# A change to a kernel

A Trainium2 kernel in raw Bass. Each change is traced through the code before it is run; then its result is given, and at the end why.

## The inputs

The reference program's inputs, by name, type and shape:

~~~text
x: float32 [4, 512, 512]
ctx_1024: float32 [4, 512, 256]
L0_attn_w_atten: float32 [1536, 512]
L0_attn_w_proj: float32 [512, 512]
L0_xattn_Wq: float32 [128, 256]
L0_xattn_bq: float32 [128]
L0_xattn_Wk: float32 [128, 256]
L0_xattn_bk: float32 [128]
L0_ffn_W_router: float32 [512, 8]
L0_ffn_We_gate: float32 [8, 512, 352]
L0_ffn_We_up: float32 [8, 512, 352]
L0_ffn_We_down: float32 [8, 352, 512]
L0_ffn_Ws_gate: float32 [512, 704]
L0_ffn_Ws_up: float32 [512, 704]
L0_ffn_Ws_down: float32 [704, 512]
~~~

## The kernel

This version passes the check below. Parts that the changes do not touch are left out, as marked.

~~~python
from contextlib import ExitStack
import numpy as np
import concourse.bass as bass
from concourse import mybir
P = 128
F32 = mybir.dt.float32
F32R = mybir.dt.float32r
I32 = mybir.dt.int32
ALU = mybir.AluOpType
ACT = mybir.ActivationFunctionType
AX_X = mybir.AxisListType.X
BATCHES, TOKENS, DIM = 4, 512, 512
CTX = 256
HEADS, HDIM = 16, 32
EXPERTS, EDIM = 8, 352
SHARED = 2
SLOTS = EXPERTS + SHARED
TT = TOKENS // P
TILES = BATCHES * TT
CC = DIM // P
GROUPS = HEADS * HDIM // P
GH = P // HDIM
STEPS = GROUPS * TT
BT = 256
BA = BT // P
BLOCKS = BATCHES * TOKENS // BT
ROUTED_BLOCKS = 2 * BLOCKS + EXPERTS - 1
SLOT_COLS = (ROUTED_BLOCKS + 1) * BA
GU_SIZE, D_SIZE = SLOTS * 2 * DIM * EDIM, SLOTS * EDIM * DIM
EXP_LAG, DIVIDE_LAG, TURN_LAG, WEIGH_LAG = 1, 2, 3, 4
HCHUNKS = [(f * P, min(P, EDIM - f * P)) for f in range((EDIM + P - 1) // P)]
NF = len(HCHUNKS)
EPS = 1e-5
SCALE = float(HDIM) ** -0.5
MASKED = -1e30
LOWEST = -3e38
def build(nc, x, ctxT, waT, wpT, wqT, wkT, bq, bk, wr, we, cosT, sinT, out):
    with ExitStack() as stack:
        def sb(name, shape, dt=F32):
            return stack.enter_context(nc.sbuf_tensor(name, shape, dt))
        def sem(name):
            return stack.enter_context(nc.semaphore(name))
# ... lines 43 to 48 left out
        xn3_d = nc.dram_tensor("xn3_d", [BATCHES * TOKENS, DIM], F32).ap()
        token_d = nc.dram_tensor("token_d", [SLOT_COLS * P, 1], I32).ap()
        y_d = nc.dram_tensor("y_d", [(ROUTED_BLOCKS + 1) * BT, DIM], F32).ap()
        attention = stack.enter_context(ExitStack())
        def sb(name, shape, dt=F32):
            return attention.enter_context(nc.sbuf_tensor(name, shape, dt))
# ... lines 55 to 101 left out
        def sb(name, shape, dt=F32):
            return stack.enter_context(nc.sbuf_tensor(name, shape, dt))
# ... lines 104 to 144 left out
        before = sb("before", [P, TILES + 1, EXPERTS])
# ... lines 146 to 157 left out
        ps = stack.enter_context(nc.psum_tensor("ps", [P, 8, 512], F32))
        S_BANK, T_BANK, O_BANK, QK_BANK, X_BANK = 0, 2, 4, 5, 6
        PROJ_BANKS = (S_BANK, S_BANK + 1, X_BANK, X_BANK + 1)
        NEXT_BANK = QK_BANK
        V_BANKS = (O_BANK, T_BANK, T_BANK + 1, O_BANK)
        XT_BANK, Y_BANK, COUNT_BANK = 3, 5, 7
        VALUES = {3 * t + at: (t, chunks) for t in range(TT) for at, chunks in enumerate(((0, 1), (2,), (3,)))}
        VALUE_COPIES = {3 * t + 3: t for t in range(TT)}
        QK_PLACES = {0: (0, (0, 1)), 1: (0, (2, 3)), 3: (1, (0, 1)), 4: (1, (2, 3))}
        ROPE_PLACES = {2: (0, (0,)), 4: (0, (1,)), 5: (1, (0,)), 7: (1, (1,))}
        CTX_QK = {1: 0, 2: 1}
        LN2_TURNS = {4: (0,), 5: (1,), 7: (2,), 8: (3,)}
        ENERGIES = {10: (0,), 11: (1,), 20: (2,), 21: (3,)}
        E_MAX, E_EXP, E_DIVIDE, E_TURN, E_COPY = 1, 2, 4, 5, 7
        MIXES = {28 + TT * t + c: (t, c) for t in range(TT) for c in range(TT)}
        MIX_ADDS = {28 + TT * t + TT: (t,) for t in range(TT)}
        LN2_SCALES = {0: 0, 1: 1, 2: 2, 3: 3}
        LN3_STATS = {33: 0, 37: 1, 41: 2, 45: 3}
        LN3_VARIANCE = 46
        LN3_SCALES = {48: 0, 49: 1, 50: 2, 51: 3}
        LN3_TURNS = {50: (0,), 51: (1,), 53: (2,), 54: (3,)}
        ROUTES = {56 + t: t for t in range(TT)}
        ROUTE, END_ROUTE = 64, 60
        CROSS_PLACES = END_ROUTE + 2
        NEXT_STATS = {22: (0, 1), 23: (2, 3)}
        NEXT_VARIANCE = 24
        NEXT_SCALES = {26: 0, 27: 1, 29: 2, 30: 3}
        NEXT_TURNS = {40: 0, 42: 1, 44: 2, 46: 3}
        NEXT_QK = 48
        PROJECTIONS = {64 + (GROUPS - 1) * t + g: (t, g) for t in range(TT) for g in range(GROUPS - 1)}
        SPLIT_PLACES = (56, 60, 64, 68, 72, 76)
        EARLY_BLOCKS, EARLY_PERIOD = 5, 7
        EARLY_GU = {1: 0, 2: 1, 3: 2}
        EARLY_TURN = 4
        EARLY_Y = {7: 0, 8: 1}
        EARLY_PLACES = (EARLY_BLOCKS - 1) * EARLY_PERIOD + 10
        COUNT_PLACE = CROSS_PLACES // 2
        def early(place, steps):
            for j in range(EARLY_BLOCKS):
                if place - j * EARLY_PERIOD in steps:
                    yield j, steps[place - j * EARLY_PERIOD]
        def later(steps, by):
            return {place + by: value for place, value in steps.items()}
        def second_ln(b):
            return b * 3 - 1
        def next_ln(b):
            return 1 if isinstance(b, int) and b == 0 else b * 3
        def third_ln(b, last):
            return b * 3 if last else b * 3 + 1
        def route_place(p):
            return END_ROUTE if isinstance(p, int) and p == BATCHES - 1 else ROUTE
        END_LN = 3 * BATCHES - 2
        def queries_keys(place, b, last, table):
            group, at = divmod(place, STEPS)
            if at in table and group + 1 < GROUPS:
                yield (b, group + 1) + table[at]
            if place - NEXT_QK in table and not last:
                yield (b + 1, 0) + table[place - NEXT_QK]
        x_loaded = sem("x_loaded")
        wa_loaded = sem("wa_loaded")
        tables_loaded = sem("tables_loaded")
        w_loaded = sem("w_loaded")
        ctx_loaded = sem("ctx_loaded")
# ... lines 221 to 286 left out
        def pass_wait(eng):
            eng.nop().then_inc(waited, 1)
        W_LOADS = 7
        STACK = 2 * 3 * GH * 16
        ROUTER_LINKS = 19
        ROPE_LINKS = 4
        def weight_chunks(gu, d):
            return ([gu[:, i:i + 2, :] for i in range(0, 2 * CC, 2)] +
                    [d[:, 0:NF - 1, :], d[0:HCHUNKS[-1][1], NF - 1, :]])
        WC = CC + 2
        RAW = 3 * 16
        def block_range(eng, e):
            lo = eng.value_load(first_i[0:1, bass.ds(e, 1)], min_val=0, max_val=ROUTED_BLOCKS - 1)
            hi = eng.value_load(first_i[0:1, bass.ds(e + 1, 1)], min_val=1, max_val=ROUTED_BLOCKS)
            return lo, hi
        x_v = x.rearrange("(b t p) d -> b p t d", p=P, t=TT)
        out_v = out.rearrange("(t p) d -> p t d", p=P)
        xn3_v = xn3_d.rearrange("(t p) d -> p t d", p=P)
        ctx_v = ctxT.rearrange("b (c p) n -> p (b c) n", p=P)
        NCTX = CTX // P
        block = stack.enter_context(nc.Block())
        @block.sync
        def _(sp):
            sp.dma_start(acc[:, 0:TT, :], x_v[0]).then_inc(x_loaded, 16)
            def load_context(p):
                sp.wait_ge(aT_done, p * TT)
                sp.dma_start(ctx_sb[:], ctx_v[:, bass.ds(p * NCTX, NCTX), :]).then_inc(ctx_loaded, 16)
            def stack_heads(b, g):
                for i, (stacks, parts) in enumerate(((qs, (rope_b, rope_b, rope_a)), (ks, (rope_b, rope_a, rope_b)))):
                    sp.wait_ge(rope_done, b * (2 * GROUPS) + (2 * g + i + 1))
                    for j, part in enumerate(parts):
                        for h in range(GH):
                            sp.dma_start(stacks[j * HDIM:(j + 1) * HDIM, g % 2, h, :].bitcast(F32),
                                         part[i][h * HDIM:(h + 1) * HDIM, :]).then_inc(stacked, 16)
            def store_xn3(p, ln):
                sp.wait_ge(ln_xn, ln * TT + TT)
                sp.dma_start(xn3_v[:, bass.ds(p * TT, TT), :], xn[:]).then_inc(xn3_stored, 16)
# ... lines 324 to 331 left out
            for loaded, moves in loads:
                if loaded is w_loaded:
                    stack_heads(0, 0)
                for dst, src in moves:
                    sp.dma_start(dst, src).then_inc(loaded, 16)
            gu_v = we[0:GU_SIZE].rearrange("(r p n) -> p r n", p=P, n=EDIM)
            d_v = we[GU_SIZE:GU_SIZE + D_SIZE].rearrange("(r n) -> r n", n=DIM)
            def load_weights(s):
                if not isinstance(s, int) or s:
                    sp.wait_ge(lo_made, s * WC)
                f0, fn = HCHUNKS[-1]
                sp.dma_start(gu_raw[:], gu_v[:, bass.ds(s * (2 * CC), 2 * CC), :]).then_inc(raw_loaded, 16)
                sp.dma_start(d_raw[:, 0:NF - 1, :], d_v[bass.ds(s * EDIM, (NF - 1) * P), :]
                             .rearrange("(f p) n -> p f n", p=P)).then_inc(raw_loaded, 16)
                sp.dma_start(d_raw[0:fn, NF - 1, :], d_v[bass.ds(s * EDIM + f0, fn), :]).then_inc(raw_loaded, 16)
            def beside(b, p, last=False):
                if p is not None:
                    load_context(p)
                for g in range(1, GROUPS):
                    stack_heads(b, g)
                if last:
                    load_weights(0)
                if p is not None:
                    store_xn3(p, third_ln(b, last))
                if not last:
                    stack_heads(b + 1, 0)
            beside(0, None)
            with sp.Fori(1, BATCHES - 1) as b:
                beside(b, b - 1)
            beside(BATCHES - 1, BATCHES - 2, last=True)
            def load_tokens(block):
                sp.dma_start(shared.x[:], xn3_v[:, bass.ds(block * BA, BA), :]).then_inc(shared.x_loaded, 16)
            load_context(BATCHES - 1)
            sp.wait_ge(yT_done, BATCHES * GROUPS)
            load_tokens(0)
            load_weights(1)
            for j in range(EARLY_BLOCKS):
                sp.wait_ge(shared.x_turned, j * BA + BA)
                load_tokens(j + 1)
            store_xn3(BATCHES - 1, END_LN + 1)
            sp.wait_ge(consts_b, 6)
            sp.dma_start(token_d.rearrange("(p n) o -> p (n o)", p=P), table_zero[:]).then_inc(table_cleared, 16)
# ... lines 374 to 379 left out
            def store_blocks(e):
                lo, hi = block_range(sp, e)
                with sp.Fori(lo, hi) as j:
                    sp.wait_ge(routed.y_out, j * BA + (BA + 2))
                    sp.dma_start(y_d[bass.ds(j * BT, BT), :].rearrange("(a p) d -> p a d", p=P), y_sb[:])\
                        .then_inc(y_stored, 16)
# ... lines 386 to 393 left out
            def store_out(j):
                sp.wait_ge(tile_done, j + 1)
                sp.dma_start(out_v[:, bass.ds(j * BA, BA), :], acc[:, bass.ds(j * BA, BA), :]).then_inc(stored, 16)
# ... lines 397 to 405 left out
        def _(pool):
# ... lines 407 to 417 left out
            def root(ln):
                pool.wait_ge(ln_var, ln + 1)
                nc.gpsimd.tensor_tensor(rstd[:], veps[:], power[:], ALU.pow).then_inc(ln_rstd, 1)
            def rotate(b, g):
                for i in range(2):
                    e = b * (2 * GROUPS) + (2 * g + i)
                    low, high = rope_a[i], rope_b[i]
                    pool.wait_ge(rope_link, e * ROPE_LINKS + 1)
                    nc.gpsimd.tensor_tensor(low[:], low[:], sin_sb[:], ALU.mult).then_inc(rope_sine, 1)
                    pool.wait_ge(rope_link, e * ROPE_LINKS + 4)
                    nc.gpsimd.tensor_tensor(low[:].bitcast(F32R), low[:], high[:], ALU.subtract).then_inc(rope_done, 1)
            def beside(b, last=False):
                if not isinstance(b, int) or b:
                    root(second_ln(b))
                rotate(b, 1)
                rotate(b, 2)
                if not last:
                    root(next_ln(b))
                rotate(b, 3)
                if not isinstance(b, int) or b:
                    root(third_ln(b, last))
                if not last:
                    rotate(b + 1, 0)
            root(0)
            pool.wait_ge(tables_loaded, 32)
            rotate(0, 0)
            beside(0)
            with pool.Fori(1, BATCHES - 1) as b:
                beside(b)
            beside(BATCHES - 1, last=True)
            root(BATCHES * 3 - 2)
            root(BATCHES * 3 - 1)
            pool.wait_ge(r_link, BATCHES * ROUTER_LINKS)
            pool.wait_ge(xn3_stored, 16 * BATCHES + 1)
            nc.gpsimd.memset(table_zero[:], 0).then_inc(consts_b, 1)
# ... lines 453 to 471 left out
            def gather(block):
                nc.gpsimd.tensor_copy(table_cur[:], table[:, bass.ds(block * BA, BA)]).then_inc(cur_copied, 1)
                pool.wait_ge(cur_copied, block + 1)
                pass_wait(pool)
                for a in range(BA):
                    pool.indirect_dma_start(out=routed.x[:, a, :], out_offset=None, in_=xn3_d,
                                            in_offset=bass.IndirectOffsetOnAxis(ap=table_cur[:, a:a + 1], axis=0))\
                        .then_inc(routed.x_loaded, 16)
# ... lines 480 to 502 left out
        def _(act):
            def copy_turned(dst, ln, tiles, banks=(X_BANK, X_BANK + 1)):
                for t in tiles:
                    act.wait_ge(ln_tr, ln * TT + t + 1)
                    nc.scalar.copy(dst[:, :, t * P:(t + 1) * P],
                                   ps[:, banks[t % 2], :].rearrange("p (c n) -> p c n", c=CC)).then_inc(ln_xnT, 1)
            def exponentials(b, n, h):
                w = (n % TT + 1) * P
                if h == 0:
                    act.wait_ge(nb_done, b * STEPS + n + 1)
                pr = probs[n % TT][:, h, 0:w]
                nc.scalar.activation(pr, pr, ACT.Exp, bias=nb[:, n % 2, h:h + 1], scale=SCALE,
                                     accum_out=sums[:, n % 2, h:h + 1]).then_inc(exp_done, 1)
            def copy_probsT(b, n, h):
                w = (n % TT + 1) * P
                if n >= 2 and h == 0:
                    act.wait_ge(pv_mm, b * STEPS + n - 1)
                act.wait_ge(pT_mm, b * HEADS * TT + GH * n + h + 1)
                nc.scalar.copy(probsT[n % 2][:, h, 0:w], ps[:, T_BANK + h % 2, 0:w]).then_inc(pT_done, 1)
            def copy_yT(b, n):
                if n % TT == TT - 1:
                    act.wait_ge(pv_mm, b * STEPS + n + 1)
                    nc.scalar.copy(yT[:, n // TT, :], ps[:, O_BANK, :]).then_inc(yT_done, 1)
            def cross(p, ln2, ln3, place):
                if place - 1 in CTX_QK:
                    i = CTX_QK[place - 1]
                    act.wait_ge(qk2_mm, p * 2 + i + 1)
                    nc.scalar.activation((q2, k2)[i][:], ps[:, X_BANK + i, :], ACT.Identity, bias=bias_sb[:, i:i + 1],
                                         scale=1.0).then_inc(qk2_done, 1)
                copy_turned(xn_xT, ln2, LN2_TURNS.get(place - 1, ()))
                for t in ENERGIES.get(place - E_EXP, ()):
                    act.wait_ge(e_nb, p * TT + t + 1)
                    nc.scalar.activation(att[:, t % 2, :], ps[:, X_BANK + t % 2, :], ACT.Exp, bias=a_nb[:, t:t + 1],
                                         scale=1.0, accum_out=a_sums[:, t:t + 1]).then_inc(e_exp, 1)
                for t in ENERGIES.get(place - E_COPY, ()):
                    act.wait_ge(aT_mm, p * TT + t + 1)
                    nc.scalar.copy(attT[:, :, t * P:(t + 1) * P],
                                   ps[:, X_BANK + t % 2, :].rearrange("p (c n) -> p c n", c=TT)).then_inc(aT_done, 1)
                copy_turned(xn_xT, ln3, LN3_TURNS.get(place - 1, ()))
                if place == route_place(p):
                    act.wait_ge(r_shift, p + 1)
                    nc.scalar.activation(r_sc[:], r_t[:], ACT.Exp).then_inc(r_exp, 1)
            def high_part(n, buf, i):
                src, dst = weight_chunks(gu_raw, d_raw)[i], weight_chunks(gu_hi[buf], d_hi[buf])[i]
                nc.scalar.copy(dst, src).then_inc(hi_made, 1)
            def copy_values(b, place):
                if place in VALUE_COPIES:
                    t = VALUE_COPIES[place]
                    act.wait_ge(v_mm, b * TT + t + 1)
                    nc.scalar.copy(v_sb[:, t, :], ps[:, V_BANKS[t], :]).then_inc(v_done, 1)
            def attend(b, p, last=False):
                if p is None:
                    for place in range(STEPS):
                        copy_values(b, place)
                for r in range(STEPS + WEIGH_LAG):
                    for h in range(GH):
# ... lines 559 to 562 left out
                        place = GH * r + h
                        if p is not None:
                            copy_values(b, place)
                        if p is not None:
                            cross(p, second_ln(b), third_ln(b, last), place)
                        if place - 1 in NEXT_TURNS and not last:
                            act.wait_ge(qk_mm, b * (2 * GROUPS) + 2 * GROUPS)
                            copy_turned(xnT, next_ln(b), (NEXT_TURNS[place - 1],), (NEXT_BANK, NEXT_BANK))
                        if place in SPLIT_PLACES and last:
                            if place == SPLIT_PLACES[0]:
                                act.wait_ge(raw_loaded, RAW)
                                act.wait_ge(stacked, BATCHES * GROUPS * STACK)
                            high_part(0, 0, SPLIT_PLACES.index(place))
                    if 0 <= r - WEIGH_LAG < STEPS:
# ... lines 577 to 583 left out
            def split(n, buf):
                act.wait_ge(slot_done, n - 1)
                act.wait_ge(raw_loaded, n * RAW + RAW)
                for i in range(WC):
                    high_part(n, buf, i)
            def turn(path, block):
                for a in range(BA):
                    act.wait_ge(path.x_turned, block * BA + a + 1)
                    nc.scalar.copy(path.xT_hi[:, :, a * P:(a + 1) * P],
                                   ps[:, XT_BANK + a, :].rearrange("p (c n) -> p c n", c=CC)).then_inc(path.xT_hi_done, 1)
            def silu_chunk(path, j, f):
                fn = HCHUNKS[f][1]
                act.wait_ge(path.gu_mm, j * NF + f + 1)
                nc.scalar.activation(sg[0:fn, f, :], ps[0:fn, f, 0:BT], ACT.Silu).then_inc(path.sg_done, 1)
            def hidden_high(path, j, f):
                fn = HCHUNKS[f][1]
                act.wait_ge(path.h_done, j * NF + NF + f + 1)
                nc.scalar.copy(h_hi[0:fn, f, :], hf[0:fn, f, :]).then_inc(path.h_hi_done, 1)
            def silu(path, j):
                for f in range(NF + 1):
                    if f < NF:
                        silu_chunk(path, j, f)
                    if f >= 1:
                        hidden_high(path, j, f - 1)
                turn(path, j + 1)
            turn(shared, 0)
            for place in range(EARLY_PLACES):
                for half in range(2):
                    cross(BATCHES - 1, END_LN, END_LN + 1, 2 * place + half)
                for j, f in early(place, later(EARLY_GU, 1)):
                    silu_chunk(shared, j, f)
                for j, f in early(place, later(EARLY_GU, 2)):
                    hidden_high(shared, j, f)
                for j, _ in early(place, {EARLY_TURN + 1: 0}):
                    turn(shared, j + 1)
            for j in range(EARLY_BLOCKS, EARLY_BLOCKS + 2):
                silu(shared, j)
            act.wait_ge(raw_loaded, 2 * RAW)
            for i in range(WC):
                high_part(1, 1, i)
            with act.Fori(EARLY_BLOCKS + 2, BLOCKS) as j:
# ... lines 625 to 636 left out
        def _(pe):
            pe.wait_ge(consts, 3)
            def turn_tile(ln, t, src, bank):
                for c in range(CC):
                    last = nc.tensor.transpose(ps[:, bank, c * P:(c + 1) * P], src[:, t, c * P:(c + 1) * P], ident[:])
                last.then_inc(ln_tr, 1)
            def turn_ln(ln, tiles, src, free):
                for t in tiles:
                    pe.wait_ge(ln_xn, ln * TT + t + 1)
                    if t < 2:
                        pe.wait_ge(free[t][0], free[t][1])
                    else:
                        pe.wait_ge(ln_xnT, ln * TT + t - 1)
                    turn_tile(ln, t, src, X_BANK + t % 2)
            def turn_next(b, t):
                ln = next_ln(b)
                pe.wait_ge(ln_xn, ln * TT + t + 1)
                if t == 0:
                    pe.wait_ge(qk_used, b * (2 * GROUPS) + 2 * GROUPS)
                else:
                    pe.wait_ge(ln_xnT, ln * TT + t)
                turn_tile(ln, t, xn1, NEXT_BANK)
            def project_qk(b, g, i, chunks):
                e = 2 * g + i
                if chunks[0] == 0 and (not isinstance(b, int) or b or e):
                    pe.wait_ge(qk_used, b * (2 * GROUPS) + e)
                for c in chunks:
                    col = i * DIM + g * P
                    last = nc.tensor.matmul(ps[:, QK_BANK, :], wa_sb[:, c, col:col + P], xnT[:, c, :],
                                            start=(c == 0), stop=(c == CC - 1))
                if CC - 1 in chunks:
                    last.then_inc(qk_mm, 1)
            def scores(b, n, h):
                g, i = divmod(n, TT)
                w = max((i + 1) * P, 2 * P)
                if h == 0:
                    pe.wait_ge(stacked, b * (GROUPS * STACK) + (g + 1) * STACK)
                if n or h >= 2:
                    pe.wait_ge(s_masked, b * HEADS * TT + GH * n + h - 1)
                nc.tensor.matmul(ps[:, S_BANK + h % 2, 0:w], qs[:, g % 2, h, i * P:(i + 1) * P],
                                 ks[:, g % 2, h, 0:w],
                                 start=True, stop=True).then_inc(s_mm, 1)
            def turn_probs(b, n, h):
                pe.wait_ge(p_ready, b * HEADS * TT + GH * n + h + 1)
                if n or h >= 2:
                    pe.wait_ge(pT_done, b * HEADS * TT + GH * n + h - 1)
                for j in range(n % TT + 1):
                    last = nc.tensor.transpose(ps[:, T_BANK + h % 2, j * P:(j + 1) * P],
                                               probs[n % TT][:, h, j * P:(j + 1) * P], ident[:])
                last.then_inc(pT_mm, 1)
            def weigh(b, n, j):
                g, i = divmod(n, TT)
                if j == 0:
                    pe.wait_ge(pT_done, b * HEADS * TT + GH * n + GH)
                    if i == 0 and g >= 1:
                        pe.wait_ge(yT_done, b * GROUPS + g)
                for h in range(GH):
                    last = nc.tensor.matmul(ps[h * HDIM:(h + 1) * HDIM, O_BANK, i * P:(i + 1) * P],
# ... lines 695 to 699 left out
            def project_out(b, t, g):
                out_mm = nc.tensor.matmul(ps[:, PROJ_BANKS[t], :], yT[:, g, t * P:(t + 1) * P], wp_sb[:, g, :],
                                          start=(g == 0), stop=(g == GROUPS - 1))
                if g == GROUPS - 1:
                    out_mm.then_inc(proj_mm, 1)
            def project_last(p):
                pe.wait_ge(yT_done, p * GROUPS + GROUPS)
                for t in range(TT):
                    project_out(p, t, GROUPS - 1)
            def cross(p, ln2, ln3, place):
                if place in CTX_QK:
                    i = CTX_QK[place]
                    w = (wq_sb, wk_sb)[i]
                    pe.wait_ge(ctx_loaded, p * 16 + 16)
                    pe.wait_ge(proj_added, p * TT + TT)
                    for c in range(NCTX):
                        last = nc.tensor.matmul(ps[:, X_BANK + i, :], w[:, c, :], ctx_sb[:, c, :],
                                                start=(c == 0), stop=(c == NCTX - 1))
                    last.then_inc(qk2_mm, 1)
                turn_ln(ln2, LN2_TURNS.get(place, ()), xn, [(qk2_done, p * 2 + 1), (qk2_done, p * 2 + 2)])
                for t in ENERGIES.get(place, ()):
                    if t < 2:
                        pe.wait_ge(ln_xnT, ln2 * TT + TT)
                    else:
                        pe.wait_ge(aT_done, p * TT + t - 1)
                    nc.tensor.matmul(ps[:, X_BANK + t % 2, :], q2[:, t * P:(t + 1) * P], k2[:], start=True, stop=True)\
                        .then_inc(e_mm, 1)
                for t in ENERGIES.get(place - E_TURN, ()):
                    pe.wait_ge(a_ready, p * TT + t + 1)
                    for c in range(TT):
                        last = nc.tensor.transpose(ps[:, X_BANK + t % 2, c * P:(c + 1) * P],
                                                   att[:, t % 2, c * P:(c + 1) * P], ident[:])
                    last.then_inc(aT_mm, 1)
                if place in MIXES:
                    t, c = MIXES[place]
                    if c == 0 and t < 2:
                        pe.wait_ge(aT_done, p * TT + TT)
                    elif c == 0:
                        pe.wait_ge(xm_added, p * TT + t - 1)
                    mix = nc.tensor.matmul(ps[:, X_BANK + t % 2, :], xn_xT[:, c, t * P:(t + 1) * P], attT[:, c, :],
                                           start=(c == 0), stop=(c == TT - 1))
                    if c == TT - 1:
                        mix.then_inc(xm_mm, 1)
                turn_ln(ln3, LN3_TURNS.get(place, ()), xn, [(xm_added, p * TT + TT - 1), (xm_added, p * TT + TT)])
                if place in ROUTES:
                    t = ROUTES[place]
                    pe.wait_ge(ln_xnT, ln3 * TT + TT)
                    for c in range(CC):
                        last = nc.tensor.matmul(ps[:, X_BANK, t * EXPERTS:(t + 1) * EXPERTS],
                                                xn_xT[:, c, t * P:(t + 1) * P], wr_sb[:, c, :],
                                                start=(c == 0), stop=(c == CC - 1))
                    if t == TT - 1:
                        last.then_inc(r_mm, 1)
            def values(b, place):
                if place in VALUES:
                    t, chunks = VALUES[place]
                    if place == 3 * (TT - 1):
                        pe.wait_ge(v_done, b * TT + 1)
                    for c in chunks:
                        v = nc.tensor.matmul(ps[:, V_BANKS[t], :], xnT[:, c, t * P:(t + 1) * P],
                                             wa_sb[:, c, 2 * DIM:3 * DIM], start=(c == 0), stop=(c == CC - 1))
                    if CC - 1 in chunks:
                        v.then_inc(v_mm, 1)
            def attend(b, p, last=False):
# ... lines 764 to 770 left out
                for r in range(STEPS + WEIGH_LAG):
# ... lines 772 to 777 left out
                    for h in range(GH):
                        if r < STEPS:
                            scores(b, r, h)
                        if 0 <= r - WEIGH_LAG < STEPS and h <= (r - WEIGH_LAG) % TT:
                            weigh(b, r - WEIGH_LAG, h)
                        if 0 <= r - TURN_LAG < STEPS:
                            turn_probs(b, r - TURN_LAG, h)
                        place = GH * r + h
                        if p is not None:
                            values(b, place)
                        if place in PROJECTIONS:
                            t, g = PROJECTIONS[place]
                            if g == 0 and t == 0:
                                if p is None:
                                    pe.wait_ge(w_loaded, 16 * W_LOADS)
                                pe.wait_ge(s_masked, b * (HEADS * TT) + HEADS * TT)
                                pe.wait_ge(yT_done, b * GROUPS + (GROUPS - 1))
                            if g == 0 and t == 2 and p is not None:
                                pe.wait_ge(r_shift, p + 1)
                                pe.wait_ge(ln_xnT, third_ln(b, last) * TT + TT)
                            project_out(b, t, g)
                        if place == NEXT_QK and not last:
                            pe.wait_ge(ln_xnT, next_ln(b) * TT + TT)
                        for what in queries_keys(place, b, last, QK_PLACES):
                            project_qk(*what)
                        if p is not None:
                            cross(p, second_ln(b), third_ln(b, last), place)
                        if place in NEXT_TURNS and not last:
                            turn_next(b, NEXT_TURNS[place])
            turn_ln(0, range(TT), xn1, [(consts, 3), (consts, 3)])
# ... lines 808 to 817 left out
            def turn(path, block):
                pe.wait_ge(path.x_loaded, block * (16 * path.loads) + 16 * path.loads)
                for a in range(BA):
                    for c in range(CC):
                        last = nc.tensor.transpose(ps[:, XT_BANK + a, c * P:(c + 1) * P], path.x[:, a, c * P:(c + 1) * P],
                                                   ident[:])
                    last.then_inc(path.x_turned, 1)
            def gate_up(path, j, buf, f):
                f0, fn = HCHUNKS[f]
                pe.wait_ge(path.h_done, j * NF + f + 1)
                for m in range(2):
                    terms = [(w, xT, m * CC + c, c) for w, xT in ((gu_hi[buf], path.xT_hi), (gu_lo[buf], path.xT_hi),
                                                                  (gu_hi[buf], path.xT_lo)) for c in range(CC)]
                    for i, (w, xT, r, c) in enumerate(terms):
                        last = nc.tensor.matmul(ps[0:fn, f, m * BT:(m + 1) * BT], w[:, r, f0:f0 + fn], xT[:, c, :],
                                                start=(i == 0), stop=(i == len(terms) - 1))
                last.then_inc(path.gu_mm, 1)
            def down(buf, f, a, bank):
                fn = HCHUNKS[f][1]
                for i, (h, w) in enumerate(((h_hi, d_hi[buf]), (h_hi, d_lo[buf]), (h_lo, d_hi[buf]))):
                    last = nc.tensor.matmul(ps[:, bank, :], h[0:fn, f, a * P:(a + 1) * P], w[0:fn, f, :],
                                            start=(f == 0 and i == 0), stop=(f == NF - 1 and i == 2),
                                            skip_group_check=True)
                return last
            def expert(path, j, buf):
                pe.wait_ge(path.xT_done, j * BA + BA)
                for f in range(NF):
                    gate_up(path, j, buf, f)
                turn(path, j + 1)
                pe.wait_ge(path.y_out, j * BA + BA)
                for f in range(NF):
                    pe.wait_ge(path.hT_done, j * NF + f + 1)
                    for a in range(BA):
                        last = down(buf, f, a, Y_BANK + a)
                        if f == NF - 1:
                            last.then_inc(path.y_mm, 1)
            turn(shared, 0)
            for place in range(EARLY_PLACES):
                for half in range(2):
                    cross(BATCHES - 1, END_LN, END_LN + 1, 2 * place + half)
                if place == COUNT_PLACE:
                    pe.wait_ge(consts_b, 6)
                    pe.wait_ge(both_done, 1)
                    flat = both[:].rearrange("p t e -> p (t e)")
                    nc.tensor.matmul(ps[:, COUNT_BANK, 0:P], tri[:], flat, start=True, stop=True)
                    nc.tensor.matmul(ps[:, COUNT_BANK, P:2 * P], ones[:], flat, start=True, stop=True)\
                        .then_inc(count_mm, 1)
                for j, f in early(place, EARLY_GU):
                    if f == 0:
                        pe.wait_ge(lo_made, WC)
                        pe.wait_ge(shared.xT_done, j * BA + BA)
                    gate_up(shared, j, 0, f)
# ... lines 870 to 898 left out
        def _(dve):
# ... lines 900 to 902 left out
            def tile_stats(b, ln, t):
                nc.vector.bn_stats(stats[:, t, :], acc[:, bass.ds(b * TT + t, 1), :]
                                   .rearrange("p o d -> p (o d)")).then_inc(ln_stats, 1)
            def variances(ln):
                per = 2 * TT
                dve.wait_ge(ln_stats, ln * per + TT)
                pass_wait(dve)
                for t in range(TT):
                    nc.vector.bn_aggr(mv[:, t, :], stats[:, t, :]).then_inc(ln_stats, 1)
                dve.wait_ge(ln_stats, ln * per + per)
                nc.vector.tensor_scalar(veps[:], mv[:, :, 1], EPS, None, ALU.add).then_inc(ln_var, 1)
            def scale(dst, b, ln, t):
                if t == 0:
                    if not isinstance(ln, int) or ln:
                        dve.wait_ge(ln_tr, ln * TT)
                    dve.wait_ge(ln_rstd, ln + 1)
                nc.vector.tensor_scalar(dst[:, t, :], acc[:, bass.ds(b * TT + t, 1), :]
                                        .rearrange("p o d -> p (o d)"), mv[:, t, 0:1], rstd[:, t:t + 1],
                                        ALU.subtract, ALU.mult).then_inc(ln_xn, 1)
            swap = [i ^ 1 for i in range(32)]
            def rope(b, g, i, steps):
                e = 2 * g + i
                links = b * (2 * GROUPS * ROPE_LINKS) + e * ROPE_LINKS
                raw, low, high = ps[:, QK_BANK, :], rope_a[i], rope_b[i]
                if 0 in steps:
                    if not isinstance(b, int) or b or g:
                        dve.wait_ge(stacked, b * (GROUPS * STACK) + g * STACK)
                    dve.wait_ge(qk_mm, b * (2 * GROUPS) + e + 1)
                    pass_wait(dve)
                    nc.vector.stream_shuffle(low[:], raw, swap).then_inc(rope_link, 1)
# ... lines 933 to 935 left out
                if 1 in steps:
                    dve.wait_ge(rope_sine, b * (2 * GROUPS) + (e + 1))
                    nc.vector.tensor_tensor(low[:], low[:], high[:], ALU.add).then_inc(rope_link, 1)
                    dve.wait_ge(rope_link, links + 3)
# ... lines 940 to 953 left out
            def divide(b, n, h):
                w = (n % TT + 1) * P
                if h == 0:
                    dve.wait_ge(exp_done, b * HEADS * TT + GH * n + GH)
                    nc.vector.reciprocal(rsum[:, n % 2, :], sums[:, n % 2, :]).then_inc(rsum_done, 1)
                    dve.wait_ge(rsum_done, b * STEPS + n + 1)
                pr = probs[n % TT][:, h, 0:w]
                nc.vector.tensor_scalar(pr, pr, rsum[:, n % 2, h:h + 1], None, ALU.mult).then_inc(p_ready, 1)
            def add_to_residual(b, t, bank, ready, added):
                dve.wait_ge(ready, b * TT + t + 1)
                tile = acc[:, bass.ds(b * TT + t, 1), :].rearrange("p o d -> p (o d)")
                nc.vector.tensor_tensor(tile, tile, ps[:, bank, :], ALU.add).then_inc(added, 1)
            def after_projection(p, ln):
                for t in range(TT):
                    add_to_residual(p, t, PROJ_BANKS[t], proj_mm, proj_added)
                    dve.wait_ge(proj_added, p * TT + t + 1)
                    pass_wait(dve)
                    tile_stats(p, ln, t)
                variances(ln)
            def route(b):
                count = [0]
                def link(ins):
                    count[0] += 1
                    ins.then_inc(r_link, 1)
                    dve.wait_ge(r_link, b * ROUTER_LINKS + count[0])
                def wide(m):
                    return m.unsqueeze(2).to_broadcast([P, TT, EXPERTS])
                logits = ps[:, X_BANK, 0:TT * EXPERTS].rearrange("p (t e) -> p t e", e=EXPERTS)
                dve.wait_ge(r_mm, b + 1)
                link(nc.vector.tensor_reduce(r_m[:], logits, AX_X, ALU.max))
                nc.vector.tensor_tensor(r_t[:], logits, wide(r_m[:]), ALU.subtract).then_inc(r_shift, 1)
                dve.wait_ge(r_exp, b + 1)
                link(nc.vector.tensor_reduce(r_m[:], r_sc[:], AX_X, ALU.add))
                link(nc.vector.reciprocal(r_m[:], r_m[:]))
                link(nc.vector.tensor_tensor(r_sc[:], r_sc[:], wide(r_m[:]), ALU.mult))
                def pick(k, values, scratch):
                    tiles = bass.ds(b * TT, TT)
                    link(nc.vector.tensor_reduce(r_m[:], values, AX_X, ALU.max))
                    link(nc.vector.tensor_copy(weight[:, k, tiles], r_m[:]))
                    link(nc.vector.tensor_tensor(scratch, values, wide(r_m[:]), ALU.is_lt))
                    link(nc.vector.scalar_tensor_tensor(out=scratch, in0=scratch, scalar=float(EXPERTS),
                                                        in1=iota8[:], op0=ALU.mult, op1=ALU.add))
                    link(nc.vector.tensor_reduce(r_m[:], scratch, AX_X, ALU.min))
                    link(nc.vector.tensor_tensor(r_oh[:], iota8[:], wide(r_m[:]), ALU.is_equal))
                    link(nc.vector.tensor_copy(onehot[:, k, tiles, :], r_oh[:]))
                pick(0, r_sc[:], r_t[:])
                link(nc.vector.scalar_tensor_tensor(out=r_t[:], in0=r_oh[:], scalar=-2.0, in1=r_sc[:],
                                                    op0=ALU.mult, op1=ALU.add))
                pick(1, r_t[:], r_t[:])
                assert count[0] == ROUTER_LINKS, count
            def cross(p, ln2, ln3, place):
                if place in LN2_SCALES:
                    if LN2_SCALES[place] == 0:
                        dve.wait_ge(xn3_stored, p * 16 + 1)
                    scale(xn, p, ln2, LN2_SCALES[place])
                for t in ENERGIES.get(place - E_MAX, ()):
                    dve.wait_ge(e_mm, p * TT + t + 1)
                    nc.vector.tensor_reduce(a_mx[:, t:t + 1], ps[:, X_BANK + t % 2, :], AX_X, ALU.max)\
                        .then_inc(e_max, 1)
                    dve.wait_ge(e_max, p * TT + t + 1)
                    nc.vector.tensor_scalar(a_nb[:, t:t + 1], a_mx[:, t:t + 1], -1.0, None, ALU.mult)\
                        .then_inc(e_nb, 1)
                for t in ENERGIES.get(place - E_DIVIDE, ()):
                    dve.wait_ge(e_exp, p * TT + t + 1)
                    nc.vector.reciprocal(a_rsum[:, t:t + 1], a_sums[:, t:t + 1]).then_inc(e_rsum, 1)
                    dve.wait_ge(e_rsum, p * TT + t + 1)
                    nc.vector.tensor_scalar(att[:, t % 2, :], att[:, t % 2, :], a_rsum[:, t:t + 1], None,
                                            ALU.mult).then_inc(a_ready, 1)
                for t in MIX_ADDS.get(place, ()):
                    add_to_residual(p, t, X_BANK + t % 2, xm_mm, xm_added)
                if place in LN3_STATS:
                    dve.wait_ge(xm_added, p * TT + LN3_STATS[place] + 1)
                    pass_wait(dve)
                    tile_stats(p, ln3, LN3_STATS[place])
                if place == LN3_VARIANCE:
                    variances(ln3)
                if place in LN3_SCALES:
                    scale(xn, p, ln3, LN3_SCALES[place])
                if place == route_place(p):
                    route(p)
            def low_part(n, buf, i):
                dve.wait_ge(hi_made, n * WC + (i + 1))
                src, high, dst = (weight_chunks(gu, d)[i] for gu, d in
                                  ((gu_raw, d_raw), (gu_hi[buf], d_hi[buf]), (gu_lo[buf], d_lo[buf])))
                nc.vector.tensor_tensor(dst, src, high.bitcast(F32), ALU.subtract).then_inc(lo_made, 1)
            def attend(b, p, last=False):
                if p is not None:
                    after_projection(p, second_ln(b))
                for r in range(STEPS + WEIGH_LAG):
                    for h in range(GH):
                        if 0 <= r - DIVIDE_LAG < STEPS:
# ... lines 1045 to 1048 left out
                        for what in queries_keys(place, b, last, ROPE_PLACES):
                            rope(*what)
                        if p is not None:
                            cross(p, second_ln(b), third_ln(b, last), place)
                        if not last:
                            for t in NEXT_STATS.get(place, ()):
                                if t == 0 and p is None:
                                    dve.wait_ge(w_loaded, 16 * W_LOADS)
                                    pass_wait(dve)
# ... lines 1058 to 1060 left out
                            if place in NEXT_SCALES:
                                scale(xn1, b + 1, next_ln(b), NEXT_SCALES[place])
                        if place in SPLIT_PLACES and last:
                            low_part(0, 0, SPLIT_PLACES.index(place))
            for t in range(TT):
# ... lines 1066 to 1081 left out
            dve.nop().then_inc(y_stored, 16)
            after_projection(BATCHES - 1, END_LN)
            count = [0]
            def link(ins):
                count[0] += 1
                ins.then_inc(d_link, 1)
                dve.wait_ge(d_link, count[0])
            within = ps[:, COUNT_BANK, 0:P].rearrange("p (t e) -> p t e", e=EXPERTS)
            def count_tokens():
                dve.wait_ge(xn3_stored, 16 * BATCHES + 1)
                nc.vector.tensor_tensor(both[:], onehot[:, 0], onehot[:, 1], ALU.add).then_inc(both_done, 1)
                link(nc.vector.memset(before[:, 0, :], 0.0))
                link(nc.vector.memset(first[:, 0:1], 0.0))
                dve.wait_ge(count_mm, 1)
                dve.wait_ge(consts_b, 6)
                link(nc.vector.tensor_copy(tots[:], ps[:, COUNT_BANK, P:2 * P].rearrange("p (t e) -> p t e", e=EXPERTS)))
                for t in range(TILES):
                    link(nc.vector.tensor_tensor(before[:, t + 1, :], before[:, t, :], tots[:, t, :], ALU.add))
# ... lines 1100 to 1120 left out
            def turn(path, block):
                for a in range(BA):
                    dve.wait_ge(path.xT_hi_done, block * BA + a + 1)
                    cols = slice(a * P, (a + 1) * P)
                    nc.vector.tensor_tensor(path.xT_lo[:, :, cols], ps[:, XT_BANK + a, :].rearrange("p (c n) -> p c n", c=CC),
                                            path.xT_hi[:, :, cols].bitcast(F32), ALU.subtract).then_inc(path.xT_done, 1)
            def gate_by_up(path, j, f):
                fn = HCHUNKS[f][1]
                dve.wait_ge(path.sg_done, j * NF + f + 1)
                nc.vector.tensor_tensor(hf[0:fn, f, :], sg[0:fn, f, :], ps[0:fn, f, BT:2 * BT], ALU.mult)\
                    .then_inc(path.h_done, 1)
            def hidden_low(path, j, f):
                fn = HCHUNKS[f][1]
                dve.wait_ge(path.h_hi_done, j * NF + f + 1)
                nc.vector.tensor_tensor(h_lo[0:fn, f, :], hf[0:fn, f, :], h_hi[0:fn, f, :].bitcast(F32),
                                        ALU.subtract).then_inc(path.hT_done, 1)
            def expert(path, j, put):
                for f in range(NF + 1):
                    if f < NF:
                        gate_by_up(path, j, f)
                    if f >= 1:
                        hidden_low(path, j, f - 1)
                turn(path, j + 1)
                for a in range(BA):
                    dve.wait_ge(path.y_mm, j * BA + a + 1)
                    put(a)
            def tile_of(j, a):
                return acc[:, bass.ds(j * BA + a, 1), :].rearrange("p o d -> p (o d)")
            def adder(j, bank):
                def add(a):
                    tile = tile_of(j, a)
                    nc.vector.tensor_tensor(tile, tile, ps[:, bank(a), :], ALU.add).then_inc(shared.y_out, 1)
                return add
            turn(shared, 0)
            for place in range(EARLY_PLACES):
                for j, a in early(place, later(EARLY_Y, 1)):
                    dve.wait_ge(shared.y_mm, j * BA + a + 1)
                    adder(j, lambda a: Y_BANK)(a)
                for half in range(2):
                    cross(BATCHES - 1, END_LN, END_LN + 1, 2 * place + half)
                for j, f in early(place, later(EARLY_GU, 1)):
                    gate_by_up(shared, j, f)
                for j, f in early(place, later(EARLY_GU, 2)):
                    hidden_low(shared, j, f)
                for j, _ in early(place, {EARLY_TURN + 1: 0}):
                    turn(shared, j + 1)
                if place == COUNT_PLACE:
                    count_tokens()
                    place_experts()
            j = EARLY_BLOCKS
            expert(shared, j, adder(j, lambda a: Y_BANK + a))
            expert(shared, j + 1, adder(j + 1, lambda a: Y_BANK + a))
# ... lines 1173 to 1184 left out
                        def store(a):
                            if a == 0:
                                dve.wait_ge(y_stored, j * 16 + 16)
                            nc.vector.tensor_copy(y_sb[:, a, :], ps[:, Y_BANK + a, :]).then_inc(routed.y_out, 1)
# ... lines 1189 to 1192 left out
                def add(a):
                    tile = tile_of(j, a)
                    nc.vector.tensor_tensor(tile, tile, ps[:, Y_BANK + a, :], ALU.add).then_inc(shared.y_out, 1)
# ... lines 1196 to 1209 left out
def rope_tables():
    theta = (1.0 / np.float32(10000.0) ** (np.arange(0, HDIM, 2, dtype=np.float32) / np.float32(HDIM))).astype(np.float32)
    angle = np.outer(np.arange(TOKENS, dtype=np.float32), theta).astype(np.float32)
    by_feature = np.repeat(np.arange(HDIM // 2), 2)
    sign = np.tile(np.array([-1.0, 1.0], np.float32), HDIM // 2)
    cos = np.cos(angle)[:, by_feature].T
    sin = (np.sin(angle)[:, by_feature] * sign).T
    return (np.ascontiguousarray(np.tile(cos, (GH, 1)), np.float32),
            np.ascontiguousarray(np.tile(sin, (GH, 1)), np.float32))
def kernel(**inputs):
# ... lines 1220 to 1240 left out
    args = [nc.dram_tensor(k, v.shape, mybir.dt.from_np(v.dtype), kind="ExternalInput").ap() for k, v in arrays.items()]
    out = nc.dram_tensor("out", (BATCHES * TOKENS, DIM), F32, kind="ExternalOutput").ap()
# ... lines 1243 to 1246 left out
~~~

## The check

Each version is built for the chip and then run in the instruction-level simulator with its race detector on. The run must end, and the outputs must be finite and agree with the reference within bounds. A version can fail by a data race, a semaphore race, a deadlock, NaN or inf, wrong values, a read of memory that it has not written, or a refusal by the build. The simulator fills memory that was never written with NaN and refuses most reads of bytes that still belong to an earlier tile.

## Change 1, to the kernel above

~~~diff
--- before.py
+++ after.py
@@ -169,22 +169,22 @@
         LN2_TURNS = {4: (0,), 5: (1,), 7: (2,), 8: (3,)}
         ENERGIES = {10: (0,), 11: (1,), 20: (2,), 21: (3,)}
         E_MAX, E_EXP, E_DIVIDE, E_TURN, E_COPY = 1, 2, 4, 5, 7
-        MIXES = {28 + TT * t + c: (t, c) for t in range(TT) for c in range(TT)}
-        MIX_ADDS = {28 + TT * t + TT: (t,) for t in range(TT)}
+        MIXES = {36 + TT * t + c: (t, c) for t in range(TT) for c in range(TT)}
+        MIX_ADDS = {36 + TT * t + TT: (t,) for t in range(TT)}
         LN2_SCALES = {0: 0, 1: 1, 2: 2, 3: 3}
-        LN3_STATS = {33: 0, 37: 1, 41: 2, 45: 3}
-        LN3_VARIANCE = 46
-        LN3_SCALES = {48: 0, 49: 1, 50: 2, 51: 3}
-        LN3_TURNS = {50: (0,), 51: (1,), 53: (2,), 54: (3,)}
-        ROUTES = {56 + t: t for t in range(TT)}
-        ROUTE, END_ROUTE = 64, 60
+        LN3_STATS = {41: 0, 45: 1, 49: 2, 53: 3}
+        LN3_VARIANCE = 54
+        LN3_SCALES = {56: 0, 57: 1, 58: 2, 59: 3}
+        LN3_TURNS = {58: (0,), 59: (1,), 61: (2,), 62: (3,)}
+        ROUTES = {64 + t: t for t in range(TT)}
+        ROUTE, END_ROUTE = 68, 68
         CROSS_PLACES = END_ROUTE + 2
         NEXT_STATS = {22: (0, 1), 23: (2, 3)}
         NEXT_VARIANCE = 24
         NEXT_SCALES = {26: 0, 27: 1, 29: 2, 30: 3}
         NEXT_TURNS = {40: 0, 42: 1, 44: 2, 46: 3}
         NEXT_QK = 48
-        PROJECTIONS = {64 + (GROUPS - 1) * t + g: (t, g) for t in range(TT) for g in range(GROUPS - 1)}
+        PROJECTIONS = {65 + (GROUPS - 1) * t + g: (t, g) for t in range(TT) for g in range(GROUPS - 1)}
         SPLIT_PLACES = (56, 60, 64, 68, 72, 76)
         EARLY_BLOCKS, EARLY_PERIOD = 5, 7
         EARLY_GU = {1: 0, 2: 1, 3: 2}
~~~

### Trace

1. The diff, hunk by hunk.
- `MIXES`: 28..43 becomes 36..51. `MIX_ADDS`: 32, 36, 40, 44 becomes 40, 44, 48, 52. Banks 6/7, `xm_mm`, `xm_added`, `acc`.
- `LN3_STATS`: 33, 37, 41, 45 becomes 41, 45, 49, 53. `LN3_VARIANCE`: 46 becomes 54. Buffers `stats`, `mv`, `veps`; semaphores `ln_stats`, `ln_var`.
- `LN3_SCALES`: 48..51 becomes 56..59 (`xn`, `ln_xn`). `LN3_TURNS`: 58, 59, 61, 62 (banks 6/7, `ln_tr`, `ln_xnT`).
- `ROUTES`: 64..67 (bank 6, `r_mm`). `ROUTE` 64 becomes 68, `END_ROUTE` 60 becomes 68. `CROSS_PLACES` becomes 70 and `COUNT_PLACE` 35.
- `PROJECTIONS`: 64..75 becomes 65..76 (banks 0, 1, 6, 7).

2. Mix and its adds. The last energies (20, 21) are copied at 27 and 28. `MIXES[36]` waits `aT_done, p * TT + TT`. At place 44, t = 2 waits `xm_added, p * TT + 1`, supplied by Vector at place 40. At 48, t = 3 waits for `p * TT + 2`, supplied at 44. Vector place 44 waits `xm_mm` for t = 1, sent by TensorE at 43. Taken alone, the mix chain closes.

3. Third-norm statistics. Place 41 waits `xm_added, p * TT + 1`, issued at 40; place 53 waits for the fourth add, issued at 52. `variances(ln3)` at 54 follows all four `bn_stats`. The next norm's variance is at 24 and its scales end at 30, so `mv` is not overwritten early.

4. The root of the third norm is taken on Pool, so Pool's order matters. For a middle batch b = 1 its `beside` is: `root(2)`, `rotate(1,1)`, `rotate(1,2)`, `root(3)`, `rotate(1,3)`, `root(third_ln)` with third_ln = 4, then `rotate(2,0)`. `root` begins with `pool.wait_ge(ln_var, ln + 1)`. Is `ln_var` = 5 available when `rotate(2,0)` is needed?
Norms done before the third one in b = 1 are 0, 1, 2 and 3, so `ln_var` is 4. The fifth increment comes only from `variances(4)` at Vector place 54.

5. When does Vector need `rotate(2,0)`? `queries_keys(place, b, last, ROPE_PLACES)` yields `(b + 1, 0) + table[place - NEXT_QK]` with `NEXT_QK = 48`. The keys 2, 4, 5, 7 give places 50, 52, 53, 55.
- Place 50: `rope(2, 0, 0, (0,))` issues the shuffle and the other step-0 work (lines 933 to 935 are left out).
- Place 52: `rope(2, 0, 0, (1,))` starts with `dve.wait_ge(rope_sine, b * (2 * GROUPS) + (e + 1))` = 2 * 8 + 1 = 17.

6. `rope_sine` count by hand. Pool adds 2 per `rotate`. `rotate(0,0)` and the three more in batch 0 make 8; `rotate(1,0)`, `(1,1)`, `(1,2)`, `(1,3)` make 16. The 17th increment is the first multiply of `rotate(2,0)`. That instruction is behind `root(4)` in Pool's own stream, and `root(4)` waits for `ln_var` = 5.

7. The cycle: Vector place 52 waits `rope_sine` 17; Pool cannot issue it before `ln_var` 5; Vector supplies `ln_var` 5 only at place 54, after place 52. At place 52 `rope` is called before `cross`, and even `cross` at 52 holds only the add for t = 3. Could another stream supply either count? In the printed code `rope_sine` is incremented only in Pool's `rotate`, and `ln_var` only in `variances`. With the old numbers the variance at 46 preceded 52, so the order agreed with Pool's. `attend` lines on Vector are partly left out (1045 to 1048, 1058 to 1060), but the printed calls fix both waits and their order.

8. Does b = 0 escape? There `p is None` and `beside(0)` takes no second or third root, so `rotate(1,0)` follows `rotate(0,3)` directly. The stop comes in b = 1, the first trip of the loop, on every schedule, because `last` is false there.

9. The last attend, b = 3, would have no `rotate(4,0)` and no next-group ropes, so it carries no such cycle. It is not reached.

10. Routing and projections. `ROUTES` 64..67 send `r_mm` at 67, Vector routes at 68, and the Exp on ScalarE is at 68 after `r_shift`. The bank-6 projection for t = 2 is at 65 + 6 = 71 and waits `r_shift, p + 1`. Projections end at 76, within 0..79. This closes.

11. The tail. `EARLY_PLACES` is 4 * 7 + 10 = 38, so cross places run 0..75 and include 68. `COUNT_PLACE` 35 lies inside 0..37, so both TensorE and Vector reach it. TensorE's last early turn is at 32. The sync stream's final `store_xn3` needs the scales at place 59, half-step place 29, ahead of 35. At 35 Vector's `both_done` precedes its wait for `count_mm`, so no printed line closes a second cycle. `place_experts` is partly left out and is not judged.

12. Bank 7 for the count. The third norm's odd tiles were copied out before `r_mm`, because `ROUTES` wait `ln_xnT, ln3 * TT + TT`. The count matmul waits `both_done`, which Vector issues after `route`. No collision follows there.

13. Weighing. The one fault is the cycle between `rope_sine` 17 and `ln_var` 5 in the first looped batch. It depends only on program order in two streams and occurs on every schedule. The moved bank uses are guarded by their waits, so no race is expected ahead of it. The forecast is a hang with Vector at place 52 and Pool in `root(4)`.

Verdict before the run: it deadlocks (chance of passing: 2 in 100).

### Result

The version deadlocked.

~~~text
DeadlockException: Deadlock detected!
simulate(): machine quiescent with 10 timeline(s) still parked — deadlock:
  Core 0: DVE waits for PL, PL waits for DVE.
  The program has branches, so an instruction said to be still to come may never run.
  Core 0: DVE is stuck at I-7871 (TensorTensor, kernel.py:938): rope_sine (Sem140) is 16 and must be >= 17. PL I-733 (TensorTensor, kernel.py:426) adds 1 on each pass of its loop, and PL is stuck in that loop at I-805; 13 more instructions would add to it.
  Core 0: PL is stuck at I-805 (TensorTensor, kernel.py:420): ln_var (Sem130) is 4 and must be >= 5. DVE I-7179 (TensorScalarPtr, kernel.py:913) adds 1 on each pass of its loop, and DVE is stuck in that loop at I-7871; 6 more instructions would add to it.
  Core 0: SP is stuck at I-9523 (FusedRegOps, just before kernel.py:323): ln_xn (Sem132) is 16 and must be >= 20. DVE I-7198 (TensorScalarPtr, kernel.py:919) adds 1 on each pass of its loop, and DVE is stuck in that loop at I-7871; 27 more instructions would add to it.
  Core 0: PE is stuck at I-4161 (Matmult, kernel.py:676): s_masked (Sem144) is 117 and must be >= 118. DVE I-9750 (ISA
~~~

## Trying a fix

Step 7 found this cycle: DVE waits for `rope_sine` 17 while Pool, in `root(4)`, waits for `ln_var` 5. Moving `LN3_VARIANCE` to 54 set it off. Pool must run `rotate(b + 1, 0)` before `root(third_ln(b, last))`; that swap keeps every moved place.

~~~diff
--- before.py
+++ after.py
@@ -435,8 +435,8 @@
                     root(next_ln(b))
                 rotate(b, 3)
+                if not last:
+                    rotate(b + 1, 0)
                 if not isinstance(b, int) or b:
                     root(third_ln(b, last))
-                if not last:
-                    rotate(b + 1, 0)
             root(0)
             pool.wait_ge(tables_loaded, 32)
~~~

Pool's last wait in `rotate(b + 1, 0)` is met at Vector place 55, so `root` follows in time for the `ln_rstd` wait at 56. Neither needs the other's result, and all counts stay. `store_xn3` still precedes the next `stack_heads`, but place 59 needs none of those stacks. The remaining risk is a second fault at the moved routing or count places, partly left out; a pass is likely. Chance of passing: 85 in 100.

The patched version passed the check.

The pass confirms that Pool's order closed the cycle, and it bears out the trace's count and tail; the patched version was not run on a chip. The patch cures the fault. "Pool must run" is too strong: by the printed tables a later `NEXT_QK` could also put the ropes behind the variance (not run). Pool now takes that root only after Vector's rope at place 55, although the variance that the root waits for comes at 54. SP's `store_xn3` still holds back `stack_heads(b + 1, 0)`, without a cycle.

## Why change 1 failed

The rule comes from the code: two in-order streams hang where each stops at a wait whose only supplier lies in the other stream, behind the wait at which that stream stops. Before the change the variance came ahead of all four next-batch rope places, which matched Pool's root before rotation. A chip would hang too (not run): the Trainium skill's page on debugging hangs lists unsatisfiable semaphore waits as a cause.

The trace in hindsight. One phrase is false: step 9 says that the last attend has no next-group ropes, but `queries_keys` still yields groups 1 to 3 of b = 3, at places 2 to 39. Only the next batch's ropes are absent, so its finding of no such cycle stands. Steps 4 to 7 decided it, and step 8's placing in batch 1 agrees with the message. The result settles step 7's doubt about the Vector lines left out of `attend`: Vector stopped at the `rope_sine` wait. The failing run never reached the routing and the tail. The patched version did, with the same places, and its pass bears out steps 10 to 12 and covers the `place_experts` that step 11 left unjudged.

To carry over. When a place table moves one engine's work, compare the new order with the fixed program order of every helper engine that serves it: here Vector's variance moved behind the next batch's `rope_sine` wait at place 52 while Pool still took the root before `rotate(b + 1, 0)`.
